# A change to a kernel

A Trainium2 kernel in raw Bass. Each change is traced through the code before it is run; then its result is given, and at the end why.

## The inputs

The reference program's inputs, by name, type and shape:

~~~text
x: float32 [2, 512, 144]
cond_1152: float32 [2, 144]
L0_cond_W_qkv: float32 [144, 432]
L0_cond_b_qkv: float32 [432]
L0_cond_W_proj: float32 [144, 144]
L0_cond_b_proj: float32 [144]
L0_cond_W_fc1: float32 [144, 576]
L0_cond_b_fc1: float32 [576]
L0_cond_W_fc2: float32 [576, 144]
L0_cond_b_fc2: float32 [144]
L0_cond_W_ada: float32 [144, 864]
L0_cond_b_ada: float32 [864]
L1_cond_g1: float32 [1]
L1_cond_g2: float32 [1]
L1_cond_qkv_w: float32 [432, 144]
L1_cond_qkv_b: float32 [432]
L1_cond_qg: float32 [1]
L1_cond_kg: float32 [1]
L1_cond_proj_w: float32 [144, 144]
L1_cond_proj_b: float32 [144]
L1_cond_fc1_w: float32 [576, 144]
L1_cond_fc1_b: float32 [576]
L1_cond_fc2_w: float32 [144, 576]
L1_cond_fc2_b: float32 [144]
L1_cond_ada_w: float32 [864, 144]
L1_cond_ada_b: float32 [864]
L2_cond_w_adaln: float32 [144, 864]
L2_cond_b_adaln: float32 [864]
L2_cond_w_qkv: float32 [144, 432]
L2_cond_b_qkv: float32 [432]
L2_cond_w_proj: float32 [144, 144]
L2_cond_b_proj: float32 [144]
L2_cond_w_gate: float32 [144, 4]
L2_cond_w1: float32 [4, 144, 576]
L2_cond_b1: float32 [4, 576]
L2_cond_w2: float32 [4, 576, 144]
L2_cond_b2: float32 [4, 144]
L3_cond_w_mod: float32 [144, 864]
L3_cond_b_mod: float32 [864]
L3_cond_w_qkv: float32 [144, 432]
L3_cond_b_qkv: float32 [432]
L3_cond_g_q: float32 [9]
L3_cond_g_k: float32 [9]
L3_cond_w_proj: float32 [144, 144]
L3_cond_b_proj: float32 [144]
L3_cond_w1: float32 [144, 576]
L3_cond_b1: float32 [576]
L3_cond_w2: float32 [576, 144]
L3_cond_b2: float32 [144]
~~~

## The kernel

This version passes the check below. Parts that the changes do not touch are left out, as marked.

~~~python
import math
from contextlib import ExitStack
import concourse.bass as bass
from concourse import mybir
ALU = mybir.AluOpType
ACT = mybir.ActivationFunctionType
AX = mybir.AxisListType
F32 = mybir.dt.float32
BF16 = mybir.dt.bfloat16
I32 = mybir.dt.int32
P = 128
B, L, C = 2, 512, 144
H, HD = 16, 9
TAIL = C - P
ONE = TAIL
FF = 4 * C
FC = -(-FF // P)
FR = FF - (FC - 1) * P
NT = L // P
NK = L // P
G = 4
NG = H // G
NE = 4
SPLIT = 3
BLOCK = 32
MROW = SPLIT * BLOCK
KW = (SPLIT - 1) * HD + BLOCK
OC = 32
STEPS = G * NK
LAYERS = 4
PHASES = LAYERS * B
JOBS = PHASES + 2
LN_EPS = 1e-6
TINY = 1e-24
GELU_CUBE = 0.044715
GELU_SCALE = (2 / math.pi) ** 0.5
FAR = 32.0
ROOT_GUESS = float(0x5F3759DF)
NORMED = (1, 3)
SHIFT1, SCALE1, SHIFT2, SCALE2 = range(4)
ADA = {SHIFT1: 0, SCALE1: 1, SHIFT2: 3, SCALE2: 4}
GATES = (2, 5)
def has_post(j):
    return j >= 2
def has_pre(j):
    return j < PHASES
def post_layer(j):
    return (j - 2) // 2
def pre_layer(j):
    return j // 2
def is_moe(j):
    return has_post(j) and post_layer(j) == 2
def normed(j):
    return has_pre(j) and pre_layer(j) in NORMED
def start_of(job, j, t):
    return j == job and isinstance(t, int) and t == 0
def experts(j):
    return (NE if is_moe(j) else 1) if has_post(j) else 0
class Steps:
    def __init__(self, sem, per):
        self.sem, self.per = sem, per
    def upto(self, j, t, k):
        return sum(NT * int(self.per(i)) for i in range(j)) + t * int(self.per(j)) + k
class Count:
    def __init__(self):
        self.base, self.n = 0, 0
    def loop(self, i, first, per):
        self.start, self.per = self.base + self.n, per
        self.base, self.n = self.start + (i - first) * per, 0
    def end_loop(self, count):
        assert self.n == self.per, f"counts in the loop's body: {self.n}"
        self.base, self.n = self.start + count * self.per, 0
    def value(self):
        return self.base + self.n
class Chain(Count):
    def __init__(self, eng, sem):
        super().__init__()
        self.eng, self.sem = eng, sem
    def __call__(self, ins):
        self.n += 1
        ins.then_inc(self.sem, 1)
        self.eng.wait_ge(self.sem, self.value())
def build(nc, a, out):
    with ExitStack() as ctx:
        def sb(name, shape, dt=F32):
            return ctx.enter_context(nc.sbuf_tensor(name, shape, dt))
        def sem(name):
            return ctx.enter_context(nc.semaphore(name))
        ps = ctx.enter_context(nc.psum_tensor("ps", [P, 8, 512], F32))
# ... lines 90 to 92 left out
        X = sb("X", [P, B * NT * C])
# ... lines 94 to 120 left out
        qk = sb("qk", [P, 2 * H, HD])
        sq = sb("sq", [P, 2 * H, HD])
        rest = sb("rest", [P, 2 * H, HD])
        q_parts = sb("q_parts", [P, H, BLOCK], BF16)
        k_parts = sb("k_parts", [P, H, KW], BF16)
        hsum = sb("hsum", [P, 2 * H])
        hvar = sb("hvar", [P, 2 * H])
# ... lines 128 to 159 left out
        W = [wset[0], wset[1], wset[2], wset[0]]
# ... lines 161 to 211 left out
        def unit(p, u):
            return p * NG + u
# ... lines 214 to 236 left out
        v_stored = Steps(sem("v_stored"), has_pre)
        qk_squared = Steps(sem("qk_squared"), lambda j: has_pre(j) and pre_layer(j) == 1)
        qk_ready = Steps(sem("qk_ready"), normed)
        high_ready = Steps(sem("high_ready"), has_pre)
        parts_ready = Steps(sem("parts_ready"), has_pre)
# ... lines 242 to 267 left out
        def rows_of(rows, j, t, g):
            n = (j % B) * H + g * G
            return rows[0:MROW].rearrange("p (n l) -> p n l", l=L)[:, n:n + G, bass.ds(t * P, P)]
        hidden = ps[:].rearrange("p n f -> p (n f)")[:, D0 * 512 + 3 * P:(D1 + 1) * 512]
        flat_bend = bend[:].rearrange("p c q -> p (c q)")
        def group_of(m, p, u):
            n = (p % B) * NT
            return m[:].rearrange("p (t h d) -> p t h d", t=B * NT, d=HD)[:, n:n + NT, bass.ds(u * G, G), :]
        @block.sync
        def _(sp):
            n_small = [0]
            def rows(dst, src, s):
                sp.dma_start(dst, src).then_inc(s, 16)
            sp.dma_start(X[:].rearrange("p (t c) -> p t c", c=C),
                         a["x"].rearrange("b (t p) c -> p (b t) c", p=P)).then_inc(x_in, 16)
# ... lines 283 to 298 left out
            def flat(name):
                return a[name].rearrange("(o n) -> o n", o=1)
            def load(l, qkv, bqkv, proj, bproj, w1=None, b1=None, w2=None, b2=None):
                w, s = W[l], w_in[l]
                rows(w["qkv"][:], a[qkv][0:P], s)
# ... lines 304 to 356 left out
        SCALED = (1, 2, 3, 4)
        W_LOADS = [16 * 12, 16 * 4, 16 * (6 + 2 + 3 + NE + 2), 16 * 12]
        RAW_LOADS = 16 * 10
        ADA_LOADS = 16 * (2 * 3 + LAYERS)
        def misc_uses(j, A, M, N, D, R):
            return A + (G - 1) * M + N + D * experts(j) + 2 * NG * R
        def attended(p):
            n = 1
            for i in range(-1, p + 1):
                R = has_pre(i + 1)
                n += sum(misc_uses(i + 1, i >= 0, i >= 0 and s < NG - 1, i >= 0 and s > 0, True, R and s > 0)
                         for s in range(NG))
                if i < p:
                    n += misc_uses(i + 1, False, R, i >= 0, False, R)
            return n
        def slots(eng, slot, count=None, per=None):
            def loop(p, last, parts):
                with eng.Fori(1, last + 1) as s:
                    if count:
                        count.loop(s, 1, per(p + 1, *parts))
                    slot(p, p + 1, s, *parts)
                if count:
                    count.end_loop(last)
            slot(-1, 0, 0, False, False, False, True, False)
            loop(-1, NG - 1, (False, False, False, True, True))
            slot(-1, 0, NG, False, True, False, False, True)
            for p in range(PHASES):
                R = has_pre(p + 1)
                slot(p, p + 1, 0, True, True, False, True, False)
                loop(p, NG - 2, (True, True, True, True, R))
                slot(p, p + 1, NG - 1, True, False, True, True, R)
                slot(p, p + 1, NG, False, R, True, False, R)
            slot(PHASES, JOBS - 1, 0, False, False, False, True, False)
            loop(PHASES, NG - 1, (False, False, False, True, False))
        X2, O, QKV, CENTRE, PROJ, HIGH, SUM, SPLIT_QK, XN1, X1 = 0, 1, 2, 3, 3, 4, 4, 5, 6, 7
        FC1, INNER, OUTER, FC2 = 8, 1, 2, 3
        ROWS = (6, 7, 8, 9, 10, 11, 12, 13)
        VALUES, TURN = 1, 3
        TURNOVER_ROWS = (6, 7, 9, 11, 13, 15, 17, 19)
        TURNOVER_MAX = 8
        def fc1_at(e):
            return FC1 + e * FC2
        def added_at(j):
            return fc1_at(experts(j)) if has_post(j) else 1
        def length(j, s, M, D, R):
            n = STEPS + (TURNOVER_MAX if is_turnover(s) else 0)
            if not M and is_turnover(s):
                n = TURN + 1
            return max(n, added_at(j) + 2 if D else 0)
        def is_turnover(s):
            return isinstance(s, int) and s == NG
        def of_maxima(p, s):
            return (p + 1, 0, TURNOVER_MAX) if is_turnover(s) else (p, s + 1, 0)
        def rows_at(n, s):
            table = TURNOVER_ROWS if is_turnover(s) else ROWS
            return table.index(n) if n in table else None
        @block.tensor
        def _(pe):
            pe.wait_ge(ident_made, 1)
            pe.wait_ge(raw_in, RAW_LOADS)
            for n, (src, dst) in enumerate(turns):
                if n >= 8:
                    pe.wait_ge(turn_sbuf, n - 7)
                k, m = src.shape[0], src.shape[1]
                pe.transpose(ps[0:m, n % 8, 0:k], src, ident[0:k, 0:k]).then_inc(turn_psum, 1)
            pe.wait_ge(turn_sbuf, len(turns))
            pe.wait_ge(ada_in, ADA_LOADS)
# ... lines 424 to 446 left out
            def use_misc():
                pe.wait_ge(misc_free, misc.value() + 1)
                misc.n += 1
            def score_keys(p, u, n, rows_stored):
                kt, h = divmod(n, G)
                if kt == 0 and h == G - 1:
                    pe.wait_ge(misc_free, rows_stored + 2)
                pe.wait_ge(exp_done, unit(p, u) * STEPS + n + 1)
                head = ((p % B) * H + u * G + h) * L
                pe.matmul(ps[:, KEYB + n % 2], k_rows[:, bass.ds(head + kt * P, P)],
                          q_rows[:, bass.ds(head, L)], start=True, stop=True).then_inc(key_scores, 1)
            def score_queries(p, u, n):
                h, qt = divmod(n, NT)
                pe.wait_ge(max_taken, unit(p, u) * STEPS + n + 1)
                head = ((p % B) * H + u * G + h) * L
                pe.matmul(ps[:, MAXB + n % 2], q_rows[0:MROW, bass.ds(head + qt * P, P)],
                          k_rows[0:MROW, bass.ds(head, L)], start=True, stop=True).then_inc(max_scores, 1)
            def turn_max(p, s, h):
                pe.wait_ge(max_split, unit(p, s) * G + h + 1)
                use_misc()
                for qt in range(NT):
                    last = pe.matmul(ps[MROW:MROW + 2, MISC, qt * P:(qt + 1) * P], mx_parts[:, h, qt, :],
                                     identb[:], start=True, stop=True)
                last.then_inc(max_rows, 1)
            def values(p, u, kt):
                pe.wait_ge(exp_done, unit(p, u) * STEPS + (kt + 1) * G + 2)
                if kt == 0:
                    pe.wait_ge(v_staged, unit(p, u) + 1)
                    pe.wait_ge(attn_t_ready, unit(p, u) + 1)
                for h in range(G):
                    last = pe.matmul(ps[OC * h:OC * (h + 1), OUTB], v_unit[:, kt, h, :], probs[:, kt, h, :],
                                     start=(kt == 0), stop=(kt == NK - 1))
                if kt == NK - 1:
                    last.then_inc(pv_done, 1)
            def turn_attn(p, u):
                pe.wait_ge(attn_t_ready, unit(p, u) + 2)
                use_misc()
                for qt in range(NT):
                    last = pe.transpose(ps[:, MISC, qt * P:(qt + 1) * P], attn_t[:, qt * P:(qt + 1) * P], ident[:])
                last.then_inc(attn_psum, 1)
            def turn_x(j, t, k):
                pe.wait_ge(x_normed.sem, x_normed.upto(j, t, k))
                pe.transpose(ps[:, D0, 0:P], xn[:, 0:P], ident[:])
                pe.transpose(ps[0:TAIL, D0, P:2 * P], xn[:, P:C], ident[:]).then_inc(xT_psum.sem, 1)
            def post(n, j, t):
                l = post_layer(j)
                if n == O:
                    pe.wait_ge(hT_ready.sem, hT_ready.upto(j, t, 0))
                    if not start_of(2, j, t):
                        pe.wait_ge(hid_ready.sem, hid_ready.upto(j, t, 0))
                    pe.wait_ge(o_staged.sem, o_staged.upto(j, t, 1))
                    pe.transpose(ps[:, D0, 0:P], o_tile[:, 0:P], ident[:])
                    pe.transpose(ps[0:TAIL, D0, P:2 * P], o_tile[:, P:C], ident[:]).then_inc(oT_psum.sem, 1)
                if n == PROJ:
                    if isinstance(t, int) and t == 0 and j % 2 == 0:
                        pe.wait_ge(w_in[l], W_LOADS[l])
                        pe.wait_ge(weights_scaled, SCALED[l])
                    pe.wait_ge(oT_ready.sem, oT_ready.upto(j, t, 1))
                    w = W[l]
                    pe.matmul(ps[:, D0, 0:C], oT[:], w["proj"][:], start=True, stop=False)
                    pe.matmul(ps[:, D0, 0:C], oT_tail[:], w["proj_tail"][:],
                              start=False, stop=True).then_inc(proj_psum.sem, 1)
                if n == X1:
                    turn_x(j, t, 1)
                if n == FC1:
                    pe.wait_ge(hT_ready.sem, hT_ready.upto(j, t, 1))
                    pe.wait_ge(parts_ready.sem, parts_ready.upto(j, t, 0))
                    if is_moe(j):
                        pe.matmul(ps[:, D0, 0:NE], hT[:], w_gate[:], start=True, stop=False)
                        pe.matmul(ps[:, D0, 0:NE], hT_tail[:], w_gate_tail[:],
                                  start=False, stop=True).then_inc(logits_psum.sem, 1)
                        pe.wait_ge(logits_read.sem, logits_read.upto(j, t, 1))
                for e in range(experts(j) + 1):
                    if n == fc1_at(e):
                        if e:
                            pe.wait_ge(hid_ready.sem, hid_ready.upto(j, t, e))
                        if e < experts(j):
                            fc1(j, t, e)
                        if e:
                            fc2(j, t, e - 1)
            def pre(n, j, t):
                l = pre_layer(j)
                if n == X2:
                    turn_x(j, t, 1 + has_post(j))
                if n == QKV:
                    if isinstance(t, int) and t == 0 and j % 2 == 0:
                        pe.wait_ge(w_in[l], W_LOADS[l])
                        pe.wait_ge(weights_scaled, SCALED[l])
                    pe.wait_ge(hT_ready.sem, hT_ready.upto(j, t, 1 + has_post(j)))
                    if not has_post(j) and not start_of(0, j, t):
                        pe.wait_ge(parts_ready.sem, parts_ready.upto(j, t, 0))
                    w = W[l]
                    pe.matmul(ps[:, D1, 0:3 * C], hT[:], w["qkv"][:], start=True, stop=False)
                    pe.matmul(ps[:, D1, 0:3 * C], hT_tail[:], w["qkv_tail"][:],
                              start=False, stop=True).then_inc(qkv_psum.sem, 1)
            def turn_rows(j, t, i):
                if i == 0:
                    pe.wait_ge(parts_ready.sem, parts_ready.upto(j, t, 1))
                use_misc()
                g, parts, step = i // 2, k_parts if i % 2 else q_parts, HD if i % 2 else 0
                for h in range(G):
                    for r in range(SPLIT):
                        last = pe.matmul(ps[r * BLOCK:(r + 1) * BLOCK, MISC, h * P:(h + 1) * P],
                                         parts[:, g * G + h, r * step:r * step + BLOCK], identb[:],
                                         start=True, stop=True)
                last.then_inc(rows_psum.sem, 1)
# ... lines 553 to 561 left out
            def fc2(j, t, e):
                w = W[post_layer(j)]
                use_misc()
                for c in range(FC):
                    last = pe.matmul(ps[:, MISC, 0:C], hid[:, (c + 1) % FC, :], w["w2"][:, e, c, :],
                                     start=(c == 0), stop=(c == FC - 1))
                last.then_inc(mlp_psum.sem, 1)
            def slot(p, j, s, A, M, N, D, R):
                rows_stored = misc.value()
                mp, mg, m0 = of_maxima(p, s)
                for n in range(length(j, s, M, D, R)):
                    m = n - m0
                    if A and n < STEPS:
                        score_keys(p, s, n, rows_stored)
                    if M and 0 <= m < STEPS:
                        if is_turnover(s) and m == 0:
                            pe.wait_ge(misc_free, misc.value() + 1)
                        score_queries(mp, mg, m)
                    if A and n == 0:
                        turn_max(p, s, G - 1)
                    if A and n % G == 1 and G < n < STEPS:
                        values(p, s, n // G - 1)
                    if M and m % NT == 1 and NT < m < STEPS:
                        turn_max(mp, mg, m // NT - 1)
                    if N and n == VALUES:
                        values(p, s - 1, NK - 1)
                    if N and n == TURN:
                        turn_attn(p, s - 1)
                    if R and rows_at(n, s) is not None:
                        turn_rows(j, s - 1, rows_at(n, s))
                    if R:
                        pre(n, j, s - 1)
                    if D and has_post(j):
                        post(n, j, s)
            slots(pe, slot, misc, misc_uses)
        @block.scalar
        def _(act):
            act.wait_ge(c_in, 32)
            act.wait_ge(tail_set, 1)
            act.activation(sT[:], cT[:], ACT.Exp, scale=-1.0)
            act.activation(sT_tail[0:TAIL], cT_tail[0:TAIL], ACT.Exp, scale=-1.0).then_inc(silu_exp, 1)
            for n, (l, g, b) in enumerate(gate_list):
                act.wait_ge(gates_psum, n + 1)
                act.activation(gate[:, l, g, b], ps[:, 2 + n % 6, 0:C],
                               ACT.Tanh if l == 1 else ACT.Copy).then_inc(gates_ready, 1)
            act.wait_ge(mods_ready, 1)
            act.wait_ge(presets, 1)
            def exps(p, u, n):
                act.wait_ge(key_scores, unit(p, u) * STEPS + n + 1)
                act.activation(probs[:, n // G, n % G], ps[:, KEYB + n % 2], ACT.Exp).then_inc(exp_done, 1)
            def store_max(p, s, h):
                act.wait_ge(max_rows, unit(p, s) * G + h + 1)
                head = ((p % B) * H + s * G + h) * L
                act.activation(q_rows[MROW:MROW + 2, bass.ds(head, L)], ps[MROW:MROW + 2, MISC],
                               ACT.Copy).then_inc(misc_free, 1)
            def modulate(j, t, k, l, first):
                b = j % B
                act.wait_ge(xT_psum.sem, xT_psum.upto(j, t, k))
                act.activation(hT[:], ps[:, D0, 0:P], ACT.Identity,
                               bias=mod[:, l, first, b:b + 1], scale=mod[:, l, first + 1, b:b + 1])
                act.activation(hT_tail[0:TAIL], ps[0:TAIL, D0, P:2 * P], ACT.Identity,
                               bias=mod_tail[0:TAIL, l, first, b:b + 1],
                               scale=mod_tail[0:TAIL, l, first + 1, b:b + 1]).then_inc(hT_ready.sem, 1)
            def square_hidden(j, t, e):
                act.wait_ge(hid_psum.sem, hid_psum.upto(j, t, e + 1))
                act.activation(flat_bend, hidden, ACT.Square, scale=GELU_CUBE ** 0.5).then_inc(hid_squared.sem, 1)
            def tanh_hidden(j, t, e):
                act.wait_ge(hid_inner.sem, hid_inner.upto(j, t, e + 1))
                act.activation(flat_bend, flat_bend, ACT.Tanh, scale=GELU_SCALE).then_inc(hid_tanh.sem, 1)
            def post(n, j, t):
                if n == O:
                    act.wait_ge(oT_psum.sem, oT_psum.upto(j, t, 1))
                    act.activation(oT[:], ps[:, D0, 0:P], ACT.Copy)
                    act.activation(oT_tail[0:TAIL], ps[0:TAIL, D0, P:2 * P], ACT.Copy).then_inc(oT_ready.sem, 1)
                if n == X1:
                    modulate(j, t, 1, post_layer(j), SHIFT2)
                if n == FC1 and is_moe(j):
                    act.wait_ge(top_ready.sem, top_ready.upto(j, t, 1))
                    act.activation(gex[:], lg[:], ACT.Exp, bias=neg_top[:]).then_inc(gate_exp.sem, 1)
                for e in range(experts(j)):
                    if n == fc1_at(e):
                        square_hidden(j, t, e)
                    if n == fc1_at(e) + INNER:
                        tanh_hidden(j, t, e)
            def pre(n, j, t):
                l = pre_layer(j)
                if n == X2:
                    modulate(j, t, 1 + has_post(j), l, SHIFT1)
                if n == QKV:
                    act.wait_ge(qkv_psum.sem, qkv_psum.upto(j, t, 1))
                    act.activation(v_all[:, bass.ds(((j % B) * NT + t) * C, C)], ps[:, D1, 2 * C:3 * C],
                                   ACT.Copy).then_inc(v_stored.sem, 1)
                    if l == 1:
                        act.activation(sq[:], ps[:, D1, 0:2 * C].rearrange("p (h d) -> p h d", d=HD),
                                       ACT.Square).then_inc(qk_squared.sem, 1)
                if n == (HIGH if normed(j) else QKV):
                    src = ps[:, D1, 0:2 * C].rearrange("p (h d) -> p h d", d=HD)
                    if normed(j):
                        act.wait_ge(qk_ready.sem, qk_ready.upto(j, t, 1))
                        src = qk[:]
                    act.activation(q_parts[:, :, 0:HD], src[:, 0:H], ACT.Copy)
                    act.activation(k_parts[:, :, 0:HD], src[:, H:2 * H], ACT.Copy).then_inc(high_ready.sem, 1)
            def store_q(j, t, g):
                act.wait_ge(rows_psum.sem, rows_psum.upto(j, t, 2 * g + 1))
                act.activation(rows_of(q_rows, j, t, g), ps[0:MROW, MISC].rearrange("p (h q) -> p h q", h=G),
                               ACT.Copy).then_inc(misc_free, 1)
            def slot(p, j, s, A, M, N, D, R):
                mp, mg, m0 = of_maxima(p, s)
                for n in range(length(j, s, M, D, R)):
                    m = n - m0
                    if A and n < STEPS:
                        exps(p, s, n)
                    if A and n == 0:
                        store_max(p, s, G - 1)
                    if M and m % NT == 1 and NT < m < STEPS:
                        store_max(mp, mg, m // NT - 1)
                    if N and n == VALUES:
                        act.wait_ge(pv_done, unit(p, s - 1) + 2)
                        act.activation(attn_t[:], ps[:, OUTB], ACT.Copy).then_inc(attn_t_ready, 1)
                    if R and rows_at(n, s) in (0, 2, 4, 6):
                        store_q(j, s - 1, rows_at(n, s) // 2)
                    if R:
                        pre(n, j, s - 1)
                    if D and has_post(j):
                        post(n, j, s)
            slots(act, slot)
        @block.vector
        def _(dve):
            link = Chain(dve, vchain)
            def scale_weights(l):
                w = W[l]
                if l not in NORMED:
                    for m in (w["qkv"][:, 0:C], w["qkv_tail"][0:ONE + 1, 0:C]):
                        dve.tensor_scalar(m, m, HD ** -0.5, None, ALU.mult)
                m = w["w2"][:, :, 0:FC - 1]
                dve.tensor_scalar(m, m, 0.5, None, ALU.mult)
                m = w["w2"][0:FR, :, FC - 1]
                dve.tensor_scalar(m, m, 0.5, None, ALU.mult)
                m = w["w2"][FR:FR + 1, :, FC - 1]
                dve.tensor_scalar(m, m, 0.5 / FAR, None, ALU.mult).then_inc(weights_scaled, 1)
            for w in wset:
                for name in ("qkv_tail", "proj_tail", "w1_tail"):
                    if name in w and (w is not wset[2] or name != "w1_tail"):
                        dve.memset(w[name][:], 0.0)
            for w in W[0], W[1], W[2]:
                dve.memset(w["w2"][FR:P, :, FC - 1], 0.0)
            dve.memset(w_gate_tail[:], 0.0).then_inc(rows_cleared, 1)
            dve.memset(q_parts[:], 0.0)
            dve.memset(k_parts[:], 0.0)
            dve.memset(oT_tail[:], 1.0)
            dve.memset(hT_tail[:], 1.0)
# ... lines 713 to 716 left out
            dve.memset(hid[:], 0.0).then_inc(presets, 1)
            dve.memset(rest[:], 0.0).then_inc(misc_free, 1)
            dve.memset(mx[:], 0.0).then_inc(exp_done, 1)
            dve.memset(st[:], 0.0).then_inc(exp_done, 1)
# ... lines 721 to 759 left out
            def maxima(p, s, n):
                h, qt = divmod(n, NT)
                dve.wait_ge(max_scores, unit(p, s) * STEPS + n + 1)
                dve.tensor_reduce(mx[:, h, qt:qt + 1], ps[:, MAXB + n % 2], AX.X, ALU.max).then_inc(max_taken, 1)
            def split_max(p, s, h):
                dve.wait_ge(max_taken, unit(p, s) * STEPS + (h + 1) * NT + 2)
                link(dve.tensor_copy(mx_parts[:, h, :, 0], mx[:, h]))
                dve.tensor_tensor(mx_parts[:, h, :, 1], mx[:, h], mx_parts[:, h, :, 0],
                                  ALU.subtract).then_inc(max_split, 1)
            def normalize(p, u):
                dve.wait_ge(attn_psum, unit(p, u) + 1)
                o = ps[:, MISC].rearrange("p (t h r) -> p t h r", t=NT, h=G)
                link(dve.reciprocal(rsum[:], o[:, :, :, HD]))
                dve.tensor_tensor(group_of(attn, p, u), o[:, :, :, 0:HD], rsum[:].unsqueeze(3).broadcast_to([P, NT, G, HD]),
                                  ALU.mult).then_inc(misc_free, 1)
            def norm_sum(l, x):
                if l == 1:
                    link(dve.tensor_tensor_reduce(tmp[:], x[:], x[:], 1.0, 0.0, ALU.mult, ALU.add, st[:, 0:1]))
                    dve.tensor_scalar(var[:], st[:, 0:1], TINY, None, ALU.max).then_inc(var_ready.sem, 1)
                else:
                    link(dve.bn_stats(st[:], x[:]))
                    dve.memset(pause[:], 0.0)
                    link(dve.bn_aggr(mv[:], st[:]))
                    dve.tensor_scalar(var[:], mv[:, 1:2], LN_EPS, None, ALU.add).then_inc(var_ready.sem, 1)
            def norm(j, t, k, l, x):
                if not (start_of(0, j, t) and k == 1):
                    dve.wait_ge(xT_psum.sem, xT_psum.upto(j, t, k - 1))
                dve.wait_ge(rstd_ready.sem, rstd_ready.upto(j, t, k))
                if l == 1:
                    dve.tensor_scalar(xn[:], x[:], rstd[:], None, ALU.mult).then_inc(x_normed.sem, 1)
                else:
                    dve.tensor_scalar(xn[:], x[:], mv[:, 0:1], rstd[:], ALU.subtract,
                                      ALU.mult).then_inc(x_normed.sem, 1)
            def route(j, t):
                dve.wait_ge(logits_psum.sem, logits_psum.upto(j, t, 1))
                dve.tensor_copy(lg[:], ps[:, D0, 0:NE]).then_inc(logits_read.sem, 1)
                dve.wait_ge(logits_read.sem, logits_read.upto(j, t, 1))
                dve.tensor_reduce(neg_top[:], lg[:], AX.X, ALU.max, negate=True).then_inc(top_ready.sem, 1)
                own = lg[:].unsqueeze(2).broadcast_to([P, NE, NE])
                other = lg[:].unsqueeze(1).broadcast_to([P, NE, NE])
                dve.tensor_tensor(above[:], other, own, ALU.is_gt)
                link(dve.tensor_tensor(ties[:], other, own, ALU.is_equal))
                link(dve.tensor_tensor(ties[:], ties[:], earlier[:], ALU.mult))
                link(dve.tensor_tensor(above[:], above[:], ties[:], ALU.add))
                link(dve.tensor_reduce(rank[:], above[:], AX.X, ALU.add))
                link(dve.tensor_scalar(rank[:], rank[:], 1.5, None, ALU.is_lt))
                dve.wait_ge(gate_exp.sem, gate_exp.upto(j, t, 1))
                link(dve.tensor_tensor(cw[:], gex[:], rank[:], ALU.mult))
                link(dve.tensor_reduce(gsum[:], cw[:], AX.X, ALU.add))
                link(dve.reciprocal(gsum[:], gsum[:]))
                link(dve.tensor_scalar(cw[:], cw[:], gsum[:], None, ALU.mult))
            def take_mlp(j, t, e):
                l, b = post_layer(j), j % B
                dve.wait_ge(mlp_psum.sem, mlp_psum.upto(j, t, e + 1))
                out = ps[:, MISC, 0:C]
                if not is_moe(j):
                    dve.tensor_tensor(tmp[:], out, gate[:, l, 1, b], ALU.mult).then_inc(mlp_read.sem, 1)
                elif e == 0:
                    dve.tensor_scalar(acc[:], out, cw[:, 0:1], None, ALU.mult).then_inc(mlp_read.sem, 1)
                else:
                    dve.scalar_tensor_tensor(out=acc[:], in0=out, scalar=cw[:, e:e + 1], in1=acc[:],
                                             op0=ALU.mult, op1=ALU.add).then_inc(mlp_read.sem, 1)
                dve.wait_ge(mlp_read.sem, mlp_read.upto(j, t, e + 1))
                dve.memset(pause[:], 0.0).then_inc(misc_free, 1)
                if e + 1 < experts(j):
                    return
                if is_moe(j):
                    link(dve.tensor_tensor(tmp[:], acc[:], gate[:, l, 1, b], ALU.mult))
                dve.tensor_tensor(X[:, bass.ds((b * NT + t) * C, C)], xa[:], tmp[:],
                                  ALU.add).then_inc(x_stored.sem, 1)
                link(dve.tensor_tensor(xm[:], xa[:], tmp[:], ALU.add))
            def root_heads():
                link(dve.tensor_scalar(newton[:].bitcast(I32), hvar[:].bitcast(I32), 1, None,
                                       ALU.logical_shift_right))
                dve.tensor_scalar(hvar[:], hvar[:], -0.5, None, ALU.mult)
                link(dve.tensor_scalar(hrstd[:].bitcast(I32), newton[:].bitcast(I32), -1.0, ROOT_GUESS,
                                       ALU.mult, ALU.add))
                for _ in range(3):
                    link(dve.tensor_tensor(newton[:], hrstd[:], hrstd[:], ALU.mult))
                    link(dve.tensor_tensor(newton[:], newton[:], hvar[:], ALU.mult))
                    link(dve.scalar_tensor_tensor(out=hrstd[:], in0=newton[:], scalar=1.5, in1=hrstd[:],
                                                  op0=ALU.add, op1=ALU.mult))
            def hidden_inner(j, t, e):
                dve.wait_ge(hid_squared.sem, hid_squared.upto(j, t, e + 1))
                dve.scalar_tensor_tensor(out=flat_bend, in0=flat_bend, scalar=1.0, in1=hidden, op0=ALU.add,
                                         op1=ALU.mult).then_inc(hid_inner.sem, 1)
            def hidden_outer(j, t, e):
                dve.wait_ge(hid_tanh.sem, hid_tanh.upto(j, t, e + 1))
                if e:
                    dve.wait_ge(mlp_psum.sem, mlp_psum.upto(j, t, e))
                dve.scalar_tensor_tensor(out=hid[:].rearrange("p c q -> p (c q)"), in0=flat_bend, scalar=1.0,
                                         in1=hidden, op0=ALU.add, op1=ALU.mult).then_inc(hid_ready.sem, 1)
            def normalize_heads(j, t):
                src = ps[:, D1, 0:2 * C].rearrange("p (h d) -> p h d", d=HD)
                heads = lambda m: m.unsqueeze(2).broadcast_to([P, 2 * H, HD])
                if pre_layer(j) == 3:
                    dve.wait_ge(v_stored.sem, v_stored.upto(j, t, 1))
                    link(dve.tensor_reduce(hsum[:], src, AX.X, ALU.add))
                    link(dve.tensor_scalar(hsum[:], hsum[:], 1.0 / HD, None, ALU.mult))
                    link(dve.tensor_tensor(qk[:], src, heads(hsum[:]), ALU.subtract))
                    link(dve.tensor_tensor(sq[:], qk[:], qk[:], ALU.mult))
                    link(dve.tensor_reduce(hvar[:], sq[:], AX.X, ALU.add))
                    link(dve.tensor_scalar(hvar[:], hvar[:], 1.0 / HD, LN_EPS, ALU.mult, ALU.add))
                    root_heads()
                    link(dve.tensor_tensor(qk[:], qk[:], heads(hrstd[:]), ALU.mult))
                    two = qk[:].rearrange("p (s h) d -> p s h d", s=2)
                    dve.tensor_tensor(two, two, head_gain[:].unsqueeze(2).broadcast_to([P, 2, H, HD]),
                                      ALU.mult).then_inc(qk_ready.sem, 1)
                else:
                    dve.wait_ge(qk_squared.sem, qk_squared.upto(j, t, 1))
                    link(dve.tensor_reduce(hvar[:], sq[:], AX.X, ALU.add))
                    link(dve.tensor_scalar(hvar[:], hvar[:], TINY, None, ALU.max))
                    root_heads()
                    for i in range(2):
                        part = hrstd[:, i * H:(i + 1) * H]
                        link(dve.tensor_scalar(part, part, one_gain[:, 2 + i:3 + i], None, ALU.mult))
                    dve.tensor_tensor(qk[:], src, heads(hrstd[:]), ALU.mult).then_inc(qk_ready.sem, 1)
            def split_qk(j, t):
                src = qk[:] if normed(j) else ps[:, D1, 0:2 * C].rearrange("p (h d) -> p h d", d=HD)
                dve.wait_ge(high_ready.sem, high_ready.upto(j, t, 1))
                part = lambda m, i: m[:, :, i * HD:(i + 1) * HD]
                dve.tensor_tensor(rest[:, 0:H], src[:, 0:H], part(q_parts, 0), ALU.subtract)
                link(dve.tensor_tensor(rest[:, H:2 * H], src[:, H:2 * H], part(k_parts, 0), ALU.subtract))
                dve.tensor_copy(part(k_parts, 3), part(k_parts, 0))
                dve.tensor_copy(part(q_parts, 1), rest[:, 0:H])
                link(dve.tensor_copy(part(k_parts, 1), rest[:, H:2 * H]))
                dve.tensor_copy(part(k_parts, 4), part(k_parts, 1))
                dve.tensor_tensor(part(q_parts, 2), rest[:, 0:H], part(q_parts, 1), ALU.subtract)
                dve.tensor_tensor(part(k_parts, 2), rest[:, H:2 * H], part(k_parts, 1),
                                  ALU.subtract).then_inc(parts_ready.sem, 1)
            def residual(n, j, t):
                l, b = post_layer(j), j % B
                here = X[:, bass.ds((b * NT + t) * C, C)]
                if has_post(j):
                    if n == SUM:
                        dve.wait_ge(proj_psum.sem, proj_psum.upto(j, t, 1))
                        link(dve.tensor_tensor(tmp[:], ps[:, D0, 0:C], gate[:, l, 0, b], ALU.mult))
                        link(dve.tensor_tensor(xa[:], here, tmp[:], ALU.add))
                        norm_sum(l, xa)
                    if n == XN1:
                        norm(j, t, 1, l, xa)
                    if n == FC1 and is_moe(j):
                        route(j, t)
                    for e in range(experts(j)):
                        if n == fc1_at(e) + INNER:
                            hidden_inner(j, t, e)
                        if n == fc1_at(e) + OUTER:
                            hidden_outer(j, t, e)
                        if n == fc1_at(e + 1):
                            take_mlp(j, t, e)
                elif n == added_at(j):
                    if not start_of(0, j, t):
                        dve.wait_ge(x_normed.sem, x_normed.upto(j, t, 0))
                    link(dve.tensor_scalar(xm[:], here, 1.0, None, ALU.mult))
                if n == added_at(j) and has_pre(j):
                    norm_sum(pre_layer(j), xm)
                if n == added_at(j) + 1 and has_pre(j):
                    norm(j, t, 1 + has_post(j), pre_layer(j), xm)
            def pre(n, j, t):
                if n == CENTRE and normed(j):
                    normalize_heads(j, t)
                if n == (SPLIT_QK if normed(j) else CENTRE):
                    split_qk(j, t)
            def store_k(j, t, g):
                dve.wait_ge(rows_psum.sem, rows_psum.upto(j, t, 2 * g + 2))
                dve.tensor_scalar(rows_of(k_rows, j, t, g), ps[0:MROW, MISC].rearrange("p (h q) -> p h q", h=G),
                                  1.0, None, ALU.mult).then_inc(misc_free, 1)
            def links(j, A, M, N, D, R):
                norm_links = lambda l: 1 if l == 1 else 2
                n = G * M + N
                if D and has_post(j):
                    n += 3 + norm_links(post_layer(j)) + (10 if is_moe(j) else 0)
                if D and has_pre(j):
                    n += norm_links(pre_layer(j)) + (not has_post(j))
                if R:
                    n += 2 + {1: 4 + 11, 3: 7 + 11}.get(pre_layer(j), 0)
                return n
            def slot(p, j, s, A, M, N, D, R):
                if isinstance(s, int) and s == 0 and j in (3, 5):
                    dve.wait_ge(w_in[2 if j == 3 else 3], W_LOADS[2 if j == 3 else 3])
                    scale_weights(2 if j == 3 else 3)
                mp, mg, m0 = of_maxima(p, s)
                for n in range(length(j, s, M, D, R)):
                    m = n - m0
                    if M and 0 <= m < STEPS:
                        maxima(mp, mg, m)
                        if m % NT == NT - 1:
                            split_max(mp, mg, m // NT)
                    if N and n == TURN:
                        normalize(p, s - 1)
                    if R and rows_at(n, s) in (1, 3, 5, 7):
                        store_k(j, s - 1, rows_at(n, s) // 2)
                    if R:
                        pre(n, j, s - 1)
                    if D:
                        residual(n, j, s)
            slots(dve, slot, link, links)
        @block.gpsimd
        def _(pool):
            link = Chain(pool, pchain)
            for m in (ident, identb):
                link(pool.memset(m[:], 0.0))
                link(pool.affine_select(out=m[:], in_=m[:], compare_op=ALU.not_equal, fill=1.0, base=0,
                                        pattern=[[-1, P]], channel_multiplier=1))
            pool.memset(v_unit[:], 0.0).then_inc(ident_made, 1)
            pool.wait_ge(ident_made, 1)
            link(pool.memset(v_unit[:, :, :, HD:HD + 1], 1.0))
            link(pool.memset(earlier[:], 0.0))
            for e in range(1, NE):
                link(pool.memset(earlier[:, e, 0:e], 1.0))
            pool.wait_ge(mods_psum, 1)
            pool.wait_ge(gates_psum, len(gate_list))
            pool.memset(W[2]["w1_tail"], 0.0).then_inc(rows_cleared, 1)
            pool.wait_ge(rows_cleared, 2)
            pool.wait_ge(turn_sbuf, len(turns))
            pool.memset(k_rows[MROW:P], -1.0).then_inc(pool_presets, 1)
            pool.wait_ge(pool_presets, 1)
            pool.wait_ge(half_ready, 1)
            def root(steps, ready, j, t, k, dst, src):
                pool.wait_ge(ready.sem, ready.upto(j, t, k))
                pool.tensor_tensor(dst, src, half[:], ALU.pow).then_inc(steps.sem, 1)
                pool.wait_ge(steps.sem, steps.upto(j, t, k))
            def stage_v(p, u):
                pool.wait_ge(pv_done, unit(p, u) + 1)
                pool.tensor_copy(v_unit[:, :, :, 0:HD], group_of(v_all, p, u)).then_inc(v_staged, 1)
                pool.wait_ge(v_staged, unit(p, u) + 1)
            def slot(p, j, s, A, M, N, D, R):
                if D and has_post(j):
                    pool.wait_ge(misc_free, attended(j - 2) + 1)
                    if not start_of(2, j, s):
                        pool.wait_ge(oT_psum.sem, oT_psum.upto(j, s, 0))
                    pool.tensor_copy(o_tile[:], attn[:, bass.ds(((j % B) * NT + s) * C, C)]).then_inc(o_staged.sem, 1)
                    pool.wait_ge(o_staged.sem, o_staged.upto(j, s, 1))
                if A:
                    pool.wait_ge(v_stored.sem, v_stored.upto(p, NT, 0))
                    stage_v(p, s)
                if D and has_post(j):
                    root(rstd_ready, var_ready, j, s, 1, rstd[:], var[:])
                if D and has_pre(j):
                    root(rstd_ready, var_ready, j, s, 1 + has_post(j), rstd[:], var[:])
            slots(pool, slot)
_OUTS = [((2, 512, 144), "float32")]
def kernel(**inputs):
# ... lines 1003 to 1008 left out
    for name, value in inputs.items():
        v = _np.ascontiguousarray(value)
        arrays[f"in_{name}_dram"] = v
        args[name] = nc.dram_tensor(f"in_{name}_dram", v.shape, _mybir.dt.from_np(v.dtype), kind="ExternalInput").ap()
    shape, dtype = _OUTS[0]
    out = nc.dram_tensor("out_0_dram", shape, _mybir.dt.from_np(_np.dtype(dtype)), kind="ExternalOutput").ap()
# ... lines 1015 to 1018 left out
~~~

## The check

Each version is built for the chip and then run in the instruction-level simulator with its race detector on. The run must end, and the outputs must be finite and agree with the reference within bounds. A version can fail by a data race, a semaphore race, a deadlock, NaN or inf, wrong values, a read of memory that it has not written, or a refusal by the build. The simulator fills memory that was never written with NaN and refuses most reads of bytes that still belong to an earlier tile.

## Change 1, to the kernel above

~~~diff
--- before.py
+++ after.py
@@ -388,27 +388,44 @@
                 slot(p, p + 1, NG, False, R, True, False, R)
             slot(PHASES, JOBS - 1, 0, False, False, False, True, False)
             loop(PHASES, NG - 1, (False, False, False, True, False))
-        X2, O, QKV, CENTRE, PROJ, HIGH, SUM, SPLIT_QK, XN1, X1 = 0, 1, 2, 3, 3, 4, 4, 5, 6, 7
+        X2, QKV = 0, 2
+        VARIANCE, ROOT, HEADS, NORMED_SPLIT = 3, 4, 5, 6
+        SPLIT, SPLIT_REST = 3, 1
+        O, PROJ, SUM, XN1, X1 = 1, 3, 4, 6, 7
         FC1, INNER, OUTER, FC2 = 8, 1, 2, 3
+        MOE_FC1, MOE_INNER, MOE_OUTER, MOE_FC2 = 8, 1, 2, 3
         ROWS = (6, 7, 8, 9, 10, 11, 12, 13)
+        NORMED_ROWS = (8, 9, 10, 11, 12, 13, 14, 15)
         VALUES, TURN = 1, 3
-        TURNOVER_ROWS = (6, 7, 9, 11, 13, 15, 17, 19)
-        TURNOVER_MAX = 8
-        def fc1_at(e):
-            return FC1 + e * FC2
+        TURNOVER_ROWS = (5, 6, 8, 10, 12, 14, 16, 18)
+        TURNOVER_MAX = 7
+        TURNOVER_LAG = 3
+        def fc1_at(j, e):
+            return MOE_FC1 + e * MOE_FC2 if is_moe(j) else FC1 + e * FC2
+        def inner_at(j, e):
+            return fc1_at(j, e) + (MOE_INNER if is_moe(j) else INNER)
+        def outer_at(j, e):
+            return fc1_at(j, e) + (MOE_OUTER if is_moe(j) else OUTER)
         def added_at(j):
-            return fc1_at(experts(j)) if has_post(j) else 1
+            return fc1_at(j, experts(j)) if has_post(j) else 1
+        def split_at(j):
+            return NORMED_SPLIT if normed(j) else SPLIT
         def length(j, s, M, D, R):
-            n = STEPS + (TURNOVER_MAX if is_turnover(s) else 0)
+            n = STEPS + of_maxima(j - 1, s)[2]
             if not M and is_turnover(s):
                 n = TURN + 1
             return max(n, added_at(j) + 2 if D else 0)
         def is_turnover(s):
             return isinstance(s, int) and s == NG
         def of_maxima(p, s):
-            return (p + 1, 0, TURNOVER_MAX) if is_turnover(s) else (p, s + 1, 0)
-        def rows_at(n, s):
-            table = TURNOVER_ROWS if is_turnover(s) else ROWS
+            if is_turnover(s):
+                return p + 1, 0, TURNOVER_MAX + TURNOVER_LAG * normed(p + 1)
+            return p, s + 1, 0
+        def rows_at(n, j, s):
+            if is_turnover(s):
+                table, n = TURNOVER_ROWS, n - TURNOVER_LAG * normed(j)
+            else:
+                table = NORMED_ROWS if normed(j) else ROWS
             return table.index(n) if n in table else None
         @block.tensor
         def _(pe):
@@ -508,7 +525,7 @@
                               start=False, stop=True).then_inc(proj_psum.sem, 1)
                 if n == X1:
                     turn_x(j, t, 1)
-                if n == FC1:
+                if n == fc1_at(j, 0):
                     pe.wait_ge(hT_ready.sem, hT_ready.upto(j, t, 1))
                     pe.wait_ge(parts_ready.sem, parts_ready.upto(j, t, 0))
                     if is_moe(j):
@@ -517,7 +534,7 @@
                                   start=False, stop=True).then_inc(logits_psum.sem, 1)
                         pe.wait_ge(logits_read.sem, logits_read.upto(j, t, 1))
                 for e in range(experts(j) + 1):
-                    if n == fc1_at(e):
+                    if n == fc1_at(j, e):
                         if e:
                             pe.wait_ge(hid_ready.sem, hid_ready.upto(j, t, e))
                         if e < experts(j):
@@ -587,8 +604,8 @@
                         values(p, s - 1, NK - 1)
                     if N and n == TURN:
                         turn_attn(p, s - 1)
-                    if R and rows_at(n, s) is not None:
-                        turn_rows(j, s - 1, rows_at(n, s))
+                    if R and rows_at(n, j, s) is not None:
+                        turn_rows(j, s - 1, rows_at(n, j, s))
                     if R:
                         pre(n, j, s - 1)
                     if D and has_post(j):
@@ -635,13 +652,13 @@
                     act.activation(oT_tail[0:TAIL], ps[0:TAIL, D0, P:2 * P], ACT.Copy).then_inc(oT_ready.sem, 1)
                 if n == X1:
                     modulate(j, t, 1, post_layer(j), SHIFT2)
-                if n == FC1 and is_moe(j):
+                if n == fc1_at(j, 0) and is_moe(j):
                     act.wait_ge(top_ready.sem, top_ready.upto(j, t, 1))
                     act.activation(gex[:], lg[:], ACT.Exp, bias=neg_top[:]).then_inc(gate_exp.sem, 1)
                 for e in range(experts(j)):
-                    if n == fc1_at(e):
+                    if n == fc1_at(j, e):
                         square_hidden(j, t, e)
-                    if n == fc1_at(e) + INNER:
+                    if n == inner_at(j, e):
                         tanh_hidden(j, t, e)
             def pre(n, j, t):
                 l = pre_layer(j)
@@ -654,7 +671,7 @@
                     if l == 1:
                         act.activation(sq[:], ps[:, D1, 0:2 * C].rearrange("p (h d) -> p h d", d=HD),
                                        ACT.Square).then_inc(qk_squared.sem, 1)
-                if n == (HIGH if normed(j) else QKV):
+                if n == (split_at(j) if normed(j) else QKV):
                     src = ps[:, D1, 0:2 * C].rearrange("p (h d) -> p h d", d=HD)
                     if normed(j):
                         act.wait_ge(qk_ready.sem, qk_ready.upto(j, t, 1))
@@ -678,8 +695,8 @@
                     if N and n == VALUES:
                         act.wait_ge(pv_done, unit(p, s - 1) + 2)
                         act.activation(attn_t[:], ps[:, OUTB], ACT.Copy).then_inc(attn_t_ready, 1)
-                    if R and rows_at(n, s) in (0, 2, 4, 6):
-                        store_q(j, s - 1, rows_at(n, s) // 2)
+                    if R and rows_at(n, j, s) in (0, 2, 4, 6):
+                        store_q(j, s - 1, rows_at(n, j, s) // 2)
                     if R:
                         pre(n, j, s - 1)
                     if D and has_post(j):
@@ -849,44 +866,51 @@
                     dve.wait_ge(mlp_psum.sem, mlp_psum.upto(j, t, e))
                 dve.scalar_tensor_tensor(out=hid[:].rearrange("p c q -> p (c q)"), in0=flat_bend, scalar=1.0,
                                          in1=hidden, op0=ALU.add, op1=ALU.mult).then_inc(hid_ready.sem, 1)
-            def normalize_heads(j, t):
+            def normalize_heads(n, j, t):
                 src = ps[:, D1, 0:2 * C].rearrange("p (h d) -> p h d", d=HD)
                 heads = lambda m: m.unsqueeze(2).broadcast_to([P, 2 * H, HD])
-                if pre_layer(j) == 3:
-                    dve.wait_ge(v_stored.sem, v_stored.upto(j, t, 1))
-                    link(dve.tensor_reduce(hsum[:], src, AX.X, ALU.add))
-                    link(dve.tensor_scalar(hsum[:], hsum[:], 1.0 / HD, None, ALU.mult))
-                    link(dve.tensor_tensor(qk[:], src, heads(hsum[:]), ALU.subtract))
-                    link(dve.tensor_tensor(sq[:], qk[:], qk[:], ALU.mult))
+                three = pre_layer(j) == 3
+                if n == VARIANCE:
+                    if three:
+                        dve.wait_ge(v_stored.sem, v_stored.upto(j, t, 1))
+                        link(dve.tensor_reduce(hsum[:], src, AX.X, ALU.add))
+                        link(dve.tensor_scalar(hsum[:], hsum[:], 1.0 / HD, None, ALU.mult))
+                        link(dve.tensor_tensor(qk[:], src, heads(hsum[:]), ALU.subtract))
+                        link(dve.tensor_tensor(sq[:], qk[:], qk[:], ALU.mult))
+                    else:
+                        dve.wait_ge(qk_squared.sem, qk_squared.upto(j, t, 1))
                     link(dve.tensor_reduce(hvar[:], sq[:], AX.X, ALU.add))
-                    link(dve.tensor_scalar(hvar[:], hvar[:], 1.0 / HD, LN_EPS, ALU.mult, ALU.add))
+                    if three:
+                        link(dve.tensor_scalar(hvar[:], hvar[:], 1.0 / HD, LN_EPS, ALU.mult, ALU.add))
+                    else:
+                        link(dve.tensor_scalar(hvar[:], hvar[:], TINY, None, ALU.max))
+                if n == ROOT:
                     root_heads()
+                if n == HEADS and three:
                     link(dve.tensor_tensor(qk[:], qk[:], heads(hrstd[:]), ALU.mult))
                     two = qk[:].rearrange("p (s h) d -> p s h d", s=2)
                     dve.tensor_tensor(two, two, head_gain[:].unsqueeze(2).broadcast_to([P, 2, H, HD]),
                                       ALU.mult).then_inc(qk_ready.sem, 1)
-                else:
-                    dve.wait_ge(qk_squared.sem, qk_squared.upto(j, t, 1))
-                    link(dve.tensor_reduce(hvar[:], sq[:], AX.X, ALU.add))
-                    link(dve.tensor_scalar(hvar[:], hvar[:], TINY, None, ALU.max))
-                    root_heads()
+                if n == HEADS and not three:
                     for i in range(2):
                         part = hrstd[:, i * H:(i + 1) * H]
                         link(dve.tensor_scalar(part, part, one_gain[:, 2 + i:3 + i], None, ALU.mult))
                     dve.tensor_tensor(qk[:], src, heads(hrstd[:]), ALU.mult).then_inc(qk_ready.sem, 1)
-            def split_qk(j, t):
+            def split_qk(n, j, t):
                 src = qk[:] if normed(j) else ps[:, D1, 0:2 * C].rearrange("p (h d) -> p h d", d=HD)
-                dve.wait_ge(high_ready.sem, high_ready.upto(j, t, 1))
                 part = lambda m, i: m[:, :, i * HD:(i + 1) * HD]
-                dve.tensor_tensor(rest[:, 0:H], src[:, 0:H], part(q_parts, 0), ALU.subtract)
-                link(dve.tensor_tensor(rest[:, H:2 * H], src[:, H:2 * H], part(k_parts, 0), ALU.subtract))
-                dve.tensor_copy(part(k_parts, 3), part(k_parts, 0))
-                dve.tensor_copy(part(q_parts, 1), rest[:, 0:H])
-                link(dve.tensor_copy(part(k_parts, 1), rest[:, H:2 * H]))
-                dve.tensor_copy(part(k_parts, 4), part(k_parts, 1))
-                dve.tensor_tensor(part(q_parts, 2), rest[:, 0:H], part(q_parts, 1), ALU.subtract)
-                dve.tensor_tensor(part(k_parts, 2), rest[:, H:2 * H], part(k_parts, 1),
-                                  ALU.subtract).then_inc(parts_ready.sem, 1)
+                if n == split_at(j):
+                    dve.wait_ge(high_ready.sem, high_ready.upto(j, t, 1))
+                    dve.tensor_tensor(rest[:, 0:H], src[:, 0:H], part(q_parts, 0), ALU.subtract)
+                    link(dve.tensor_tensor(rest[:, H:2 * H], src[:, H:2 * H], part(k_parts, 0), ALU.subtract))
+                    dve.tensor_copy(part(k_parts, 3), part(k_parts, 0))
+                    dve.tensor_copy(part(q_parts, 1), rest[:, 0:H])
+                    link(dve.tensor_copy(part(k_parts, 1), rest[:, H:2 * H]))
+                if n == split_at(j) + SPLIT_REST:
+                    dve.tensor_copy(part(k_parts, 4), part(k_parts, 1))
+                    dve.tensor_tensor(part(q_parts, 2), rest[:, 0:H], part(q_parts, 1), ALU.subtract)
+                    dve.tensor_tensor(part(k_parts, 2), rest[:, H:2 * H], part(k_parts, 1),
+                                      ALU.subtract).then_inc(parts_ready.sem, 1)
             def residual(n, j, t):
                 l, b = post_layer(j), j % B
                 here = X[:, bass.ds((b * NT + t) * C, C)]
@@ -898,14 +922,14 @@
                         norm_sum(l, xa)
                     if n == XN1:
                         norm(j, t, 1, l, xa)
-                    if n == FC1 and is_moe(j):
+                    if n == fc1_at(j, 0) and is_moe(j):
                         route(j, t)
                     for e in range(experts(j)):
-                        if n == fc1_at(e) + INNER:
+                        if n == inner_at(j, e):
                             hidden_inner(j, t, e)
-                        if n == fc1_at(e) + OUTER:
+                        if n == outer_at(j, e):
                             hidden_outer(j, t, e)
-                        if n == fc1_at(e + 1):
+                        if n == fc1_at(j, e + 1):
                             take_mlp(j, t, e)
                 elif n == added_at(j):
                     if not start_of(0, j, t):
@@ -916,10 +940,9 @@
                 if n == added_at(j) + 1 and has_pre(j):
                     norm(j, t, 1 + has_post(j), pre_layer(j), xm)
             def pre(n, j, t):
-                if n == CENTRE and normed(j):
-                    normalize_heads(j, t)
-                if n == (SPLIT_QK if normed(j) else CENTRE):
-                    split_qk(j, t)
+                if normed(j):
+                    normalize_heads(n, j, t)
+                split_qk(n, j, t)
             def store_k(j, t, g):
                 dve.wait_ge(rows_psum.sem, rows_psum.upto(j, t, 2 * g + 2))
                 dve.tensor_scalar(rows_of(k_rows, j, t, g), ps[0:MROW, MISC].rearrange("p (h q) -> p h q", h=G),
@@ -947,8 +970,8 @@
                             split_max(mp, mg, m // NT)
                     if N and n == TURN:
                         normalize(p, s - 1)
-                    if R and rows_at(n, s) in (1, 3, 5, 7):
-                        store_k(j, s - 1, rows_at(n, s) // 2)
+                    if R and rows_at(n, j, s) in (1, 3, 5, 7):
+                        store_k(j, s - 1, rows_at(n, j, s) // 2)
                     if R:
                         pre(n, j, s - 1)
                     if D:
~~~

### Trace

1. Hunks in order.
   - Constants: `SPLIT` becomes a local of `build`. `VARIANCE`, `ROOT`, `HEADS`, `NORMED_SPLIT`, `SPLIT_REST`, the `MOE_*` names and `NORMED_ROWS` are new. `TURNOVER_ROWS` starts at 5, `TURNOVER_MAX` is 7 and `TURNOVER_LAG` is 3.
   - Helpers: `fc1_at`, `inner_at`, `outer_at`, `split_at`, `of_maxima`, `length` and `rows_at` now depend on `j`.
   - Tensor engine: FC1, FC2 and row-turn steps (banks D0, D1, MISC; `misc_free`).
   - Scalar engine: the gate exp and MLP steps (`fc1_at`, `inner_at`), the high-part step (`q_parts`, `k_parts`) and row stores.
   - Vector engine: `normalize_heads` and `split_qk` spread over steps (`hsum`, `hvar`, `hrstd`, `newton`, `qk`, `sq`, `rest`, `parts_ready`, `vchain`), the route and MLP steps in `residual`, plus row stores.
   - No buffer or semaphore is added.

2. Does the local `SPLIT` break the module's `SPLIT = 3`? `MROW` and `KW` are computed at module level. The printed uses inside `build` are in `split_at`, as a step number, and `for r in range(SPLIT)` in `turn_rows`; both are called after the assignment, and the value is again 3. Three blocks of rows are still written. Use on lines left out is not visible.

3. Are `fc1_at` and its companions numerically new? For a plain job, FC1 is at 8, inner 9, outer 10 and FC2 11. For MoE, `8 + 3*e` gives 8, 11, 14, 17, 20, with inner +1 and outer +2. Every value matches the old one. `added_at` is 11 or 20, or 1 for jobs without a post. The post schedule is unmoved.

4. `length` calls `of_maxima(j - 1, s)`. Every turnover call passes `p, p + 1` (or -1, 0), so `j - 1 == p`. Non-normed turnover: m0 = 7, length 23, last row step 18. Normed: m0 = 10, length 26, rows at 8, 9, 11, 13, 15, 17, 19, 21. A loop variable makes `is_turnover` false, giving 0 and length at least 16. `NORMED_ROWS` ends at 15, so all eight uses in `misc_uses` occur and the assert in `end_loop` holds.

5. Does the number of links still match `links`? Layer 3: four links plus two at VARIANCE, eleven in `root_heads` (two, then three times three), one at HEADS: 18 = 7+11. Layer 1: two, eleven, two: 15 = 4+11. `split_qk` has one link after the second `rest` and one on `part(k_parts, 1)`: 2. Steps 3 to 7 all lie inside every R slot. The totals agree.

6. Could values crossing the new step borders be read stale? The Trainium skill warns that DRAIN does not make a same-engine read-after-write safe, so each border needs a wait.
   - VARIANCE to ROOT: the last `hvar` write is linked.
   - ROOT to HEADS: the last `hrstd` write is linked.
   - HEADS to split: `qk` increments `qk_ready`; ScalarE waits for it and raises `high_ready`, which VectorE awaits before reading `qk`.
   - Split to rest: `rest` is linked, and `part(q_parts, 1)` precedes the linked `part(k_parts, 1)` copy, on a strict FIFO engine.

   Each border has its wait.

7. What now runs between those parts? At step 4 `residual` does SUM on `tmp`, `xa`, `st`, `mv`, `pause`, `var`; at 6 `norm` writes `xn`; `maxima` and `split_max` write `mx` and `mx_parts`. The head chain and the split use `hsum`, `hvar`, `hrstd`, `newton`, `qk`, `sq`, `rest`, `q_parts`, `k_parts`. The names do not meet, so the interleaving overwrites nothing it needs.

8. Bank D1: layer 1 reads `src` in PSUM at HEADS, step 5, two steps later than before. Can TensorE overwrite it? The next D1 writer is FC1 at 8, behind `parts_ready.upto(j, t, 0)`; in slot s=1 that is tile 0 of the same job, raised at VectorE step 7 after HEADS. Without a post, jobs 0 and 1 are non-normed and the next QKV waits on `parts_ready`. ScalarE's D1 reads are over: layer 1 awaits `qk_squared`, layer 3 `v_stored`. For non-normed jobs, ScalarE's part copies end before `high_ready`, and then VectorE reads D1. No collision appears.

9. Reuse of `q_parts` and `k_parts`: rows in a normed slot are read up to step 15. ScalarE's next write is in the next R slot, behind QKV through `qk_ready`, or `qkv_psum` directly. TensorE issues that QKV after the last row matmul, and the skill gives MATMULs completion in program order. The writes are ordered behind the reads.

10. Does the later split deadlock a normed slot? VectorE step 6 waits on `high_ready`, given at ScalarE step 6, which needs `qk_ready` from VectorE step 5 and `exps(6)`. TensorE step 6 issues those scores without needing VectorE 6. TensorE step 7 issues scores before X1, whose `x_normed` comes from VectorE 6. VectorE 7 then gets its maxima, raises `parts_ready`, and TensorE 8 turns row 0. There is no cycle.

11. MISC order in normed slots: step 8 row 0 is freed by ScalarE. Step 9 is turn_max then row 1; `store_max` frees the first and `store_k` the second. Step 11 is row 3, then `fc2`, which waits for the row's free; VectorE does `store_k` before `take_mlp`. For MoE jobs 6 and 7, step 14 newly holds row 6 and fc2 for expert 1: ScalarE runs `store_q` before its post work, so the free arrives. Its `hid_ready` came at VectorE step 13. Step 15 has row 7, and `store_k` precedes `hidden_inner`. Producers and consumers keep one order.

12. Turnover, non-normed: attention turn at 3, `parts_ready` at VectorE 4, rows at 5 and 6, maxima at 7. `score_queries` first waits on `misc_free >= misc.value() + 1`, so both group-0 row stores have ended. VectorE step 3 runs `normalize` before the split, freeing MISC for row 0. Rows end at 18, and `turn_max` at m=13, n=20, waits for every earlier free before the next phase reads groups 1 to 3. Normed adds 3 to all of these: parts at 7, rows at 8 and 9, maxima at 10, last row 21, turn_max 23. The spacing to maxima matches the old one (6, 7, 8; 19, 21).

13. `attended` counts uses, not steps, and the turnover's first use is still the attention turn. GpSimd's wait therefore means what it did.

14. Weighing: the riskiest new access is the step-7 `part(q_parts, 2)` and `part(k_parts, 2)` arithmetic, split from its producers; the link on `part(k_parts, 1)` closes it, and turn 0 of the rows awaits `parts_ready`. The new MISC sharing at step 14 closes by program order on ScalarE. No fault was found, so a pass is forecast, with residual doubt over left-out lines.

Verdict before the run: it passes the check (chance of passing: 90 in 100).

### Result

The version passed the check.

## Why change 1 passed

A near version deadlocked:

~~~text
DeadlockException: Deadlock detected!
simulate(): machine quiescent with 23 timeline(s) still parked — deadlock:
  core 0 I-10519: parked on SemWait { wait: SyncWait { sync_type: semaphore, id: 164, ant_name: Some("rows_psum"), wait_mode: sem_ge_imm, wait_value: Some(89), wait_reg: None }, receive_overhead_ns: 8 }
  core 0 I-119: parked on SemWait { wait: SyncWait { sync_type: semaphore, id: 155, ant_name: Some("mlp_psum"), wait_mode: sem_ge_imm, wait_value: Some(8), wait_reg: None }, receive_overhead_ns: 0 }
[cut]
~~~

From that version to this one:

~~~diff
--- before.py
+++ after.py
@@ -398,6 +398,7 @@
         NORMED_ROWS = (8, 9, 10, 11, 12, 13, 14, 15)
         VALUES, TURN = 1, 3
-        TURNOVER_ROWS = (6, 7, 9, 11, 13, 15, 17, 19)
-        TURNOVER_MAX = 8
+        TURNOVER_ROWS = (5, 6, 8, 10, 12, 14, 16, 18)
+        TURNOVER_MAX = 7
+        TURNOVER_LAG = 3
         def fc1_at(j, e):
             return MOE_FC1 + e * MOE_FC2 if is_moe(j) else FC1 + e * FC2
@@ -411,5 +412,5 @@
             return NORMED_SPLIT if normed(j) else SPLIT
         def length(j, s, M, D, R):
-            n = STEPS + (TURNOVER_MAX if is_turnover(s) else 0)
+            n = STEPS + of_maxima(j - 1, s)[2]
             if not M and is_turnover(s):
                 n = TURN + 1
@@ -418,7 +419,12 @@
             return isinstance(s, int) and s == NG
         def of_maxima(p, s):
-            return (p + 1, 0, TURNOVER_MAX) if is_turnover(s) else (p, s + 1, 0)
+            if is_turnover(s):
+                return p + 1, 0, TURNOVER_MAX + TURNOVER_LAG * normed(p + 1)
+            return p, s + 1, 0
         def rows_at(n, j, s):
-            table = TURNOVER_ROWS if is_turnover(s) else NORMED_ROWS if normed(j) else ROWS
+            if is_turnover(s):
+                table, n = TURNOVER_ROWS, n - TURNOVER_LAG * normed(j)
+            else:
+                table = NORMED_ROWS if normed(j) else ROWS
             return table.index(n) if n in table else None
         @block.tensor
~~~

The riskiest place is the turnover slot of a normed job. There `split_qk` now spans steps 6 and 7, so `parts_ready` rises at VectorE step 7. TensorE's row 0 waits for it (`parts_ready.upto(j, t, 1)`), and in each step ScalarE runs `store_q` before `pre`.

The near version kept the turnover's row 0 at step 6 for every job. ScalarE step 6 then waits in `store_q` for `rows_psum` before it copies the high parts in `pre`. VectorE step 6 waits for `high_ready`, and TensorE waits for `parts_ready`: a cycle.

The message fits. Eight increments a tile put 64 behind jobs 0 and 1 and 24 behind three tiles of job 2, so 88 + 1 = 89 is row 0 of tile 3 of job 2. That is the turnover of the first normed job. The `mlp_psum` wait is likely a consequence; its line is not identified by the message.

Here `n - TURNOVER_LAG * normed(j)` moves row 0 to step 8 and row 1 to 9, after `high_ready` (6) and `parts_ready` (7). The maxima move with them, to step 10. Non-normed jobs split at 3 and 4 and turn row 0 at 5.

The deciding rule comes from the code: each engine runs its waits in program order.

On a chip. No chip run of this version is shown, and a pass in the simulator leaves that open.

The trace in hindsight. Step 12 decided it: in a normed turnover it puts the parts at 7 and the rows at 8 and 9. It did not set out the ScalarE order of `store_q` before `pre`; step 10 tested only an ordinary normed slot for a cycle, and step 14 named the `q_parts` arithmetic as the riskiest access instead.

One slip in step 12: "Normed adds 3 to all of these" follows a list that includes the attention turn, which stays at step 3, since `TURN` has no lag.

Step 2 left uses of `SPLIT` on unseen lines open, and step 8 rested on the left-out `fc1`; the pass in the simulator shows no fault from either there.

To carry over. When a producer is spread over later steps of a shared step schedule, recheck each table that places its consumers, the turnover's included. On each engine, check whether the consumer's wait precedes work that the producer still needs.
